# A change to a kernel

A Trainium2 kernel in raw Bass. Each change is traced through the code before it is run; then its result is given, and at the end why.

## The inputs

From the reference program:

~~~python
kernel_name = 'mk_cond_resid_d4_seqx_r8_14c954'
~~~

The reference program's inputs, by name, type and shape:

~~~text
x: float32 [32, 32, 512]
itok_Bx16_0_63: int32 [32, 16]
itok_B_207_1644: int32 [32]
itok_B_2_6: int32 [32]
itok_B_0_23: int32 [32]
itok_B_0_7: int32 [32]
L0_cond_Wq: float32 [4096, 512]
L0_cond_Wk: float32 [1024, 512]
L0_cond_Wv: float32 [1024, 512]
L0_cond_Wo: float32 [512, 4096]
L0_cond_q_norm_w: float32 [128]
L0_cond_k_norm_w: float32 [128]
L0_cond_k_cache: float32 [64, 32, 8, 128]
L0_cond_v_cache: float32 [64, 32, 8, 128]
L1_cond_W_gate: float32 [1376, 512]
L1_cond_W_up: float32 [1376, 512]
L1_cond_W_down: float32 [512, 1376]
L1_cond_A_gate: float32 [1, 16, 16, 512]
L1_cond_B_gate: float32 [1, 16, 1376, 16]
L1_cond_A_up: float32 [1, 16, 16, 512]
L1_cond_B_up: float32 [1, 16, 1376, 16]
L1_cond_A_down: float32 [1, 16, 16, 1376]
L1_cond_B_down: float32 [1, 16, 512, 16]
L2_cond_W: float32 [512, 512]
L2_cond_b: float32 [512]
L2_cond_lora_As: float32 [32, 512, 16]
L2_cond_lora_Bs: float32 [32, 16, 512]
L3_cond_W: float32 [512, 512]
L3_cond_Wr: float32 [8, 512]
L3_cond_A: float32 [8, 16, 512]
L3_cond_B: float32 [8, 512, 16]
~~~

## The kernel

This version passes the check below. Parts that the changes do not touch are left out, as marked.

~~~python
from contextlib import ExitStack
import numpy as np
import concourse.bass as bass
from concourse import mybir
from concourse.alu_op_type import AluOpType as ALU
ACT = mybir.ActivationFunctionType
AX = mybir.AxisListType
F32 = mybir.dt.float32
I32 = mybir.dt.int32
P = 128
B, S, HID = 32, 32, 512
TOK = B * S
TILES = TOK // P
SEQ_PER_TILE = P // S
KT = HID // P
D = 128
HQ, HK = 32, 8
REP = HQ // HK
HALVES = 2
HKH = HK // HALVES
HQH = HQ // HALVES
PAGES, PSIZE, NPP = 64, 32, 16
L = PSIZE * NPP
CHUNKS = L // P
KEYS = L + S
STEPS = HALVES * TILES
PAIRS = SEQ_PER_TILE * HKH
BLOCKS = REP * HKH // 4 + 2
SCALE = 1.0 / float(np.sqrt(D))
ATT_EPS = 1e-6
NEG = -1e30
BIG = 3.0e38
F = 1376
FT = -(-F // P)
FLAST = F - (FT - 1) * P
RANK = 16
SEQ_PER_GROUP = P // RANK
GROUPS = B // SEQ_PER_GROUP
GTOK = TOK // GROUPS
E3 = 8
AR = E3 * RANK + E3
NTOK = 512
PI = 3.14159265358979
PI_SAFE = float(np.nextafter(np.float32(np.pi), np.float32(0)))
# ... lines 45 to 47 left out
ROUND = 12582912.0
C_IDENT = 0
C_KEY = C_IDENT + P
C_FREQ = C_KEY + L
C_STEP = C_FREQ + D // 2
C_OWN = C_STEP + 1
C_EXPERT = C_OWN + GTOK
C_FIRST = C_EXPERT + E3
C_COLS = C_FIRST + E3
def constants():
    c = np.zeros((P, C_COLS), np.float32)
    row = np.arange(P)
    c[:, C_IDENT:C_IDENT + P] = np.eye(P)
    c[:, C_KEY:C_KEY + L] = np.arange(L)
    c[:, C_FREQ:C_FREQ + D // 2] = (1.0 / np.float32(10000.0) ** (
        np.arange(0, D, 2, dtype=np.float32) / np.float32(D))).astype(np.float32)
    c[:, C_STEP] = row % S
    c[:, C_OWN:C_OWN + GTOK] = row[:, None] // RANK == np.arange(GTOK)[None, :] // S
    c[:, C_EXPERT:C_EXPERT + E3] = np.arange(E3)
    c[:, C_FIRST:C_FIRST + E3] = E3 - np.arange(E3)
    return c
BANK_ORDER = [("block", 0), ("block", 1), ("block", 2), ("turn", 0), ("block", 3), ("turn", 1),
              ("block", 4), ("turn", 2), ("block", 5), ("turn", 3), ("turn", 4), ("out", 0)]
PROLOGUE_USES = 11
SC0 = 512 - L // 2
MM_BANKS = 3
def bank_use(what, n, tile=None, step=None, last=False):
    i = BANK_ORDER.index((what, n))
    if last:
        u = PROLOGUE_USES + len(BANK_ORDER) * (STEPS - 1)
        return u % MM_BANKS, u // MM_BANKS
    if tile is not None and isinstance(tile, int) and tile == 0:
        return i % MM_BANKS, i // MM_BANKS
    if step is None:
        step = tile - 1
    u = PROLOGUE_USES + i
    return u % MM_BANKS, u // MM_BANKS + (len(BANK_ORDER) // MM_BANKS) * step
def block_slots(n):
    return (2 * n, 2 * n + 1)
def turn_slot(m):
    return 2 * m + 5
def build(nc, t):
    with ExitStack() as whole:
        def sem(name):
            return whole.enter_context(nc.semaphore(name))
        def sb(scope, name, shape, dt=F32):
            return scope.enter_context(nc.sbuf_tensor(name, shape, dt))
        def ps(scope, name, shape, dt=F32):
            return scope.enter_context(nc.psum_tensor(name, shape, dt))
        ident = sb(whole, "ident", [P, P])
        own = sb(whole, "own", [P, GTOK])
        small = sb(whole, "small", [P, 2 * E3])
        ids = sb(whole, "ids", [1, 2 * B], I32)
        y = sb(whole, "y", [P, TILES, HID])
        att = ExitStack()
        wqkv = sb(att, "wqkv", [P, BLOCKS, KT, 512])
        wo = sb(att, "wo", [P, HQH, HID])
        xt = sb(att, "xt", [P, KT, P])
        qT = sb(att, "qT", [P, 2, HKH, SEQ_PER_TILE, P])
        kTn = sb(att, "kTn", [P, SEQ_PER_TILE, HKH * S])
        vN = sb(att, "vN", [P, 2, HKH, D])
        kc = sb(att, "kc", [P, 2, NPP + 1, HKH * PSIZE])
        vc = sb(att, "vc", [P, 2, CHUNKS, HKH * D])
        probs = sb(att, "probs", [P, 2, L + P])
        pT = sb(att, "pT", [P, 2, L])
        pT_own = sb(att, "pT_own", [P, SEQ_PER_TILE, 2, P])
        oT = sb(att, "oT", [P, HQH, P])
        mask = sb(att, "mask", [P, 2, KEYS])
        keyno = sb(att, "keyno", [P, L])
        rows = sb(att, "rows", [P, 80])
        seqlen_i = rows[:, 0:B].bitcast(I32)
        seqlen = rows[:, B:2 * B]
        minv, psum_, rinv = rows[:, 64:66], rows[:, 66:68], rows[:, 68:70]
        rows2 = sb(att, "rows2", [P, 16])
        ss, var, rstd, halfs = (rows2[:, 4 * j:4 * j + 4] for j in range(4))
        table = sb(att, "table", [B, NPP], I32)
        vrow = sb(att, "vrow", [P, HALVES * B, CHUNKS], I32)
        vrow_now = sb(att, "vrow_now", [P, 2, CHUNKS], I32)
        cosq = sb(att, "cosq", [P, TILES, D])
        sinq = sb(att, "sinq", [P, TILES, D])
        cosk = sb(att, "cosk", [P, TILES, D])
        sink = sb(att, "sink", [P, TILES, D])
        sq = sb(att, "sq", [P, 512])
        tq = sb(att, "tq", [P, 512])
        rc = sb(att, "rc", [P, 512])
        rs = sb(att, "rs", [P, 512])
        qn = sb(att, "qn", [P, 512])
        sc = ps(att, "sc", [P, 1024])
        pt_ps = ps(att, "pt_ps", [P, 1024])
        o_ps = ps(att, "o_ps", [P, 512])
        mm = ps(att, "mm", [P, MM_BANKS, 512])
        seqtok_i = sq[:, 0:TILES].bitcast(I32)
        pos = sq[:, TILES:2 * TILES]
        freq = sq[:, 64:128]
        step_ = sq[:, 128:129]
        wq_row, wk_row = sq[:, 129:129 + D], sq[:, 129 + D:129 + 2 * D]
        vpage_i = pT[:, 0, 0:B * CHUNKS].bitcast(I32)
        vpage = pT[:, 1, 0:B * CHUNKS]
        ang, turns, red, trig = tq, rc, rs, qn
        sin_t, cos_t = probs[:, 0, 0:512], probs[:, 1, 0:512]
        att.close()
        rest = ExitStack()
        b_gu = sb(rest, "b_gu", [P, GROUPS, 2, F])
        w_f0 = sb(rest, "w_f0", [P, 2, KT, P])
        sb(rest, "gap0", [P, 256])
        xA = sb(rest, "xA", [P, KT, TOK])
        act_t = sb(rest, "act_t", [P, FT, TOK])
        a_d = sb(rest, "a_d", [P, GROUPS, FT, SEQ_PER_GROUP * RANK])
# ... lines 156 to 174 left out
        def carve(n):
            a = off[0]
            off[0] += n
            return pool_[:, a:a + n]
# ... lines 179 to 184 left out
        b3 = carve(HID)
        lang_i = carve(TILES).bitcast(I32)
        assert off[0] <= 2 * GROUPS * F
        off[0] = 0
# ... lines 189 to 198 left out
        const_in = sem("const_in")
        setup_in = sem("setup_in")
        table_in = sem("table_in")
        xt_in = sem("xt_in")
        y_in = sem("y_in")
        w_in = [sem(f"w_in{n}") for n in range(BLOCKS)]
        wo_in = sem("wo_in")
        k_in = [sem(f"k_in{j}") for j in range(2)]
        v_in = [sem(f"v_in{j}") for j in range(2)]
        vrow_made = sem("vrow_made")
        zeroed = sem("zeroed")
        vrow_ready = sem("vrow_ready")
        setup_v = sem("setup_v")
        setup_a = sem("setup_a")
        tables_made = sem("tables_made")
        block_done = sem("block_done")
        squared = sem("squared")
        summed = sem("summed")
        var_made = sem("var_made")
        rstd_made = sem("rstd_made")
        scaled = sem("scaled")
        cos_done = sem("cos_done")
        sin_done = sem("sin_done")
        roped = sem("roped")
        turned = sem("turned")
        turn_read = sem("turn_read")
        own_k_in = sem("own_k_in")
        v_read = sem("v_read")
        bank_free = [sem(f"bank_free{j}") for j in range(MM_BANKS)]
        scored = sem("scored")
        new_masked = sem("new_masked")
# ... lines 230 to 280 left out
        def spread_group(raw, group, g, n):
            return (group.rearrange("p k (b r) -> p k b r", b=SEQ_PER_GROUP),
                    raw[:, SEQ_PER_GROUP * g:SEQ_PER_GROUP * (g + 1)].rearrange("p b (k r) -> p k b r", k=n))
        block = whole.enter_context(nc.Block())
        @block.sync
        def _(sp):
            def load_w(n, half):
                sp.dma_start(wqkv[:, n], t["wqkv"][half, n]).then_inc(w_in[n], 16)
            def load_wo(half):
                sp.dma_start(wo[:], t["wo"][half]).then_inc(wo_in, 16)
            def gather(b, half, parity):
                _, pages = nc.values_load_multi_w_load_instructions(
                    bass.at_runtime_partition(table[0:1, :], b), engines=(mybir.EngineType.SP,),
                    min_val=0, max_val=PAGES - 1,
                    skip_runtime_bounds_check_because="block tables hold page numbers")
                for j, page in enumerate(pages):
                    sp.dma_start(kc[:, parity, j, :],
                                 t["kcache"][half, bass.ds(page, 1)].rearrange("o d k -> (o d) k")
                                 ).then_inc(k_in[parity], 16)
            def gather_when_free(b, half, parity):
                sp.wait_ge(scored, HKH * (B * half + b - 1))
                gather(b, half, parity)
            def adapters(first, count, most):
                _, found = nc.values_load_multi_w_load_instructions(
                    ids[0:1, bass.ds(first, count)], engines=(mybir.EngineType.SP,), min_val=0, max_val=most,
                    skip_runtime_bounds_check_because="adapter numbers are below the adapters' count")
                return found
            sp.dma_start(table[:], t["table"]).then_inc(table_in, 16)
            sp.dma_start(xt[:], t["xt"][0]).then_inc(xt_in, 16)
            load_w(0, 0)
            sp.dma_start(ident[:], t["const"][:, C_IDENT:C_IDENT + P]).then_inc(ident_in, 16)
            sp.dma_start(keyno[:], t["const"][:, C_KEY:C_KEY + L]).then_inc(keyno_in, 16)
            for n in range(1, BLOCKS):
                load_w(n, 0)
# ... lines 315 to 318 left out
            sp.wait_ge(ids_in, 16)
            sp.dma_start(own[:], t["const"][:, C_OWN:C_OWN + GTOK]).then_inc(const_in, 16)
            sp.dma_start(small[:], t["const"][:, C_EXPERT:C_EXPERT + 2 * E3]).then_inc(const_in, 16)
            sp.dma_start(y[:], t["x"]).then_inc(y_in, 16)
            gather(1, 0, 1)
# ... lines 324 to 326 left out
            for n in range(BLOCKS):
                if n == 4:
                    gather_when_free(28, 0, 0)
                sp.wait_ge(block_done, BLOCKS * (TILES - 1) + n + 1)
                load_w(n, 1)
            for b in range(29, B):
# ... lines 333 to 337 left out
            with sp.Fori(1, B // 2 - 1) as pair:
                for j in range(2):
                    gather_when_free(2 * pair + j, 1, j)
            sp.wait_ge(turned, 5 * STEPS)
            with sp.Fori(0, GROUPS) as g:
                for j, r in enumerate(adapters(g * SEQ_PER_GROUP, SEQ_PER_GROUP, 15)):
# ... lines 344 to 347 left out
            def load_f(f, j):
                sp.dma_start(w_f[j][:].rearrange("p w k m -> p (w k m)"),
                             t["w_gu"][bass.ds(f, 1)].rearrange("o p c -> (o p) c")).then_inc(wf_in[j], 16)
            def spread_f(f, j, m):
                sp.dma_start(b_f[:, j, :, :, 0:m].rearrange("p g w m -> p (g w) m"),
                             b_gu[:, :, :, bass.ds(f * P, m)].rearrange("p g w m -> p (g w) m")
                             ).then_inc(bf_in[j], 16)
            sp.wait_ge(block_done, BLOCKS * STEPS)
            load_f(0, 0)
            load_f(1, 1)
# ... lines 358 to 364 left out
            spread_f(1, 1, P)
            sp.wait_ge(out_done, STEPS)
            sp.wait_ge(y_added, STEPS)
            sp.wait_ge(o_free, STEPS * PAIRS + 1)
            sp.dma_start(w_d[:], t["w_d"]).then_inc(wd_in, 16)
            def load_a_d(h):
                with sp.Fori(0, GROUPS // 2) as g:
                    for j, r in enumerate(adapters(g * SEQ_PER_GROUP + h * (B // 2), SEQ_PER_GROUP, 15)):
                        sp.dma_start(a_d_raw[:, bass.ds(g * SEQ_PER_GROUP + j, 1)].rearrange("p o c -> p (o c)"),
                                     t["a_d"][bass.ds(r, 1)].rearrange("o p c -> (o p) c")).then_inc(ad_in, 16)
# ... lines 375 to 381 left out
            def next_f(f, j, m):
                sp.wait_ge(gu_done, 4 * (f - 1))
                load_f(f, j)
                spread_f(f, j, m)
# ... lines 386 to 404 left out
                                 t["b2"][bass.ds(r, 1)].rearrange("o p c -> (o p) c")).then_inc(l23_in, 16)
            sp.dma_start(w3, t["w3"]).then_inc(l23_in, 16)
            sp.dma_start(ar3, t["ar3"]).then_inc(l23_in, 16)
            sp.dma_start(b3, t["b3"]).then_inc(l23_in, 16)
            sp.dma_start(lang_i, t["lang"]).then_inc(l23_in, 16)
            for tile in range(TILES):
                sp.wait_ge(res_made, tile + 1)
                sp.dma_start(t["out"][:, tile, :], res[:, tile, :]).then_inc(out_sent, 16)
            sp.wait_ge(out_sent, 16 * TILES)
        L23_ALL = 16 * (6 + B)
        @block.tensor
        def _(pe):
            def project(n, part, tile, half1):
                b, before = bank_use("block", n, tile=tile)
                if part == 0:
                    if n == 0:
                        pe.wait_ge(xt_in, 16 * (tile + 1))
                    pe.wait_ge(w_in[n], half1)
                    if not isinstance(before, int) or before > 0:
                        pe.wait_ge(bank_free[b], before)
                for k in (2 * part, 2 * part + 1):
                    last = nc.tensor.matmul(mm[:, b], xt[:, k], wqkv[:, n, k], start=(k == 0), stop=(k == KT - 1))
                if part == 1:
                    last.then_inc(block_done, 1)
            def turn(m, tile):
                b, before = bank_use("turn", m, tile=tile)
                pe.wait_ge(roped, 5 * tile + m + 1)
                pe.wait_ge(bank_free[b], before)
                for h in range(4):
                    last = nc.tensor.transpose(mm[:, b, h * P:(h + 1) * P], qn[:, h * P:(h + 1) * P], ident[:])
                last.then_inc(turned, 1)
            def scores(s, k, par):
                b, g = k // HKH, k % HKH
                pe.wait_ge(masked, PAIRS * s + k)
                if k == 0:
                    pe.wait_ge(turn_read, 5 * (s + 1))
                if g == 0:
                    pe.wait_ge(k_in[b % 2], 16 * NPP * (2 * s + b // 2 + 1))
                    pe.wait_ge(own_k_in, SEQ_PER_TILE * s + b + 1)
                q = qT[:, par, g, b, :]
                nc.tensor.matmul(sc[:, SC0:512], q, kc[:, b % 2, 0:NPP // 2, PSIZE * g:PSIZE * g + PSIZE],
                                 start=True, stop=True)
                nc.tensor.matmul(sc[:, 512:SC0 + KEYS], q, kc[:, b % 2, NPP // 2:NPP + 1, PSIZE * g:PSIZE * g + PSIZE],
                                 start=True, stop=True).then_inc(scored, 1)
            def turn_probs(s, k):
                pe.wait_ge(normed, PAIRS * s + k + 1)
                pe.wait_ge(pt_read, 2 * (PAIRS * s + k))
                for c in range(CHUNKS):
                    nc.tensor.transpose(pt_ps[:, c * P:(c + 1) * P], probs[:, k % 2, c * P:(c + 1) * P], ident[:])
                c0 = L - S * (k // HKH)
                nc.tensor.transpose(pt_ps[:, L:L + P], probs[:, k % 2, c0:c0 + P], ident[:]).then_inc(probs_turned, 1)
            def values(s, k, par):
                b, g = k // HKH, k % HKH
                pe.wait_ge(pt_read, 2 * (PAIRS * s + k + 1))
                pe.wait_ge(o_free, PAIRS * s + k + 1)
                if g == 0:
                    pe.wait_ge(v_in[b % 2], 16 * CHUNKS * (2 * s + b // 2 + 1))
                for c in range(CHUNKS):
                    nc.tensor.matmul(o_ps[:, 0:P], vc[:, b % 2, c, D * g:D * g + D],
                                     pT[:, k % 2, c * P:(c + 1) * P], start=(c == 0), stop=False)
                if k == 0:
                    pe.wait_ge(v_read, s + 1)
                nc.tensor.matmul(o_ps[:, 0:P], vN[:, par, g, :], pT_own[:, b, k % 2, :],
                                 start=False, stop=True).then_inc(pv_done, 1)
            def output(s, half1, last):
                b, before = bank_use("out", 0, step=s, last=last)
                pe.wait_ge(o_free, PAIRS * (s + 1) + 1)
                pe.wait_ge(wo_in, half1)
                pe.wait_ge(bank_free[b], before)
                for h in range(HQH):
                    mmul = nc.tensor.matmul(mm[:, b], oT[:, h, :], wo[:, h, :], start=(h == 0), stop=(h == HQH - 1))
                mmul.then_inc(out_done, 1)
            def step(s, par, last=False):
                for k in range(PAIRS):
                    if not last:
                        w_half = 16 * (1 + (s + 1) // TILES)
                        for m in range(5):
                            if turn_slot(m) == k:
                                turn(m, s + 1)
                        for n in range(BLOCKS):
                            if k in block_slots(n):
                                project(n, k - 2 * n, s + 1, w_half)
                    if k + 2 < PAIRS:
                        scores(s, k + 2, par)
                    elif not last:
                        scores(s + 1, k + 2 - PAIRS, 1 - par)
                    values(s, k, par)
                    if k + 1 < PAIRS:
                        turn_probs(s, k + 1)
                    elif not last:
                        turn_probs(s + 1, 0)
                output(s, 16 * (1 + s // TILES), last)
            pe.sem_inc(probs_turned, 2)
            pe.wait_ge(ident_in, 16)
            for what, n in BANK_ORDER[:PROLOGUE_USES]:
                if what == "block":
                    project(n, 0, 0, 16)
                    project(n, 1, 0, 16)
                else:
                    turn(n, 0)
            scores(0, 0, 0)
            scores(0, 1, 0)
            turn_probs(0, 0)
            with pe.Fori(0, STEPS // 2 - 1) as i:
                step(2 * i, 0)
                step(2 * i + 1, 1)
            step(STEPS - 2, 0)
            step(STEPS - 1, 1, last=True)
            pe.wait_ge(y_added, STEPS)
            for tile in range(TILES):
                for k in range(KT):
                    last = nc.tensor.transpose(bank[:, tile, k * P:(k + 1) * P], y[:, tile, k * P:(k + 1) * P], ident[:])
                last.then_inc(y_turned, 1)
            pe.wait_ge(agu_spread, 2 * GROUPS)
            pe.wait_ge(xa_made, TILES)
            for w in range(2):
                for g in range(GROUPS):
                    o = bank[:, 2 * w + g // 2, GTOK * (g % 2):GTOK * (g % 2) + GTOK]
                    for k in range(KT):
                        last = nc.tensor.matmul(o, a_gu[:, w, g, k, :],
                                                xA[:, k, GTOK * g:GTOK * (g + 1)], start=(k == 0), stop=(k == KT - 1))
                    if g % 2 == 1:
# ... lines 527 to 602 left out
            for tile in range(TILES):
                o = bank[:, tile // 3, AR * (tile % 3):AR * (tile % 3) + AR]
                for k in range(KT):
                    last = nc.tensor.matmul(o, xA[:, k, tile * P:(tile + 1) * P], ar3[:, k, :],
                                            start=(k == 0), stop=(k == KT - 1))
            last.then_inc(hr_done, 1)
            for tile in range(TILES):
                if tile >= 2:
                    pe.wait_ge(xnat_made, tile - 1)
                for k in range(KT):
                    last = nc.tensor.transpose(bank[:, 3 + tile % 2, k * P:(k + 1) * P], xA[:, k, tile * P:(tile + 1) * P], ident[:])
                last.then_inc(x_turned, 1)
            for h in range(2):
# ... lines 616 to 618 left out
                for tile in range(4 * h, 4 * h + 4):
                    last = nc.tensor.transpose(bank[:, 3 + h, P * (tile % 4):P * (tile % 4) + P], hg[:, tile, :], ident[:])
                last.then_inc(hg_turned, 1)
            for tile in range(TILES):
                o = bank[:, 5 + tile % 3, :]
                if tile >= 3:
                    pe.wait_ge(res_made, tile - 2)
                for k in range(KT):
                    nc.tensor.matmul(o, xA[:, k, tile * P:(tile + 1) * P], w3[:, k, :], start=(k == 0), stop=False)
                pe.wait_ge(hgt_made, tile // 4 + 1)
                nc.tensor.matmul(o, hgT[:, tile, :], b3, start=False, stop=True).then_inc(lin3_done, 1)
        @block.scalar
        def _(act):
            def square(n, tile):
                b, _ = bank_use("block", n, tile=tile)
                act.wait_ge(block_done, BLOCKS * tile + n + 1)
                i = 5 * tile + n
                act.wait_ge(summed, i)
                nc.scalar.activation(sq[:], mm[:, b], ACT.Square).then_inc(squared, 1)
            def read_v(tile, par):
                b, _ = bank_use("block", 5, tile=tile)
                act.wait_ge(block_done, BLOCKS * tile + 6)
                r = nc.scalar.copy(vN[:, par].rearrange("p g d -> p (g d)"), mm[:, b])
                r.then_inc(v_read, 1)
                act.wait_ge(v_read, tile + 1)
                act.sem_inc(bank_free[b], 1)
            def read_turned(m, tile, par):
                b, _ = bank_use("turn", m, tile=tile)
                act.wait_ge(turned, 5 * tile + m + 1)
                if m < 4:
                    nc.scalar.copy(qT[:, par, m].rearrange("p b (h t) -> p b h t", h=REP),
                                   mm[:, b].rearrange("p (h b t) -> p b h t", h=REP, b=SEQ_PER_TILE)
                                   ).then_inc(turn_read, 1)
                else:
                    if not isinstance(tile, int) or tile > 0:
                        act.wait_ge(own_k_in, SEQ_PER_TILE * tile)
                    nc.scalar.copy(kTn[:].rearrange("p b (g t) -> p b g t", g=HKH),
                                   mm[:, b].rearrange("p (g b t) -> p b g t", g=HKH, b=SEQ_PER_TILE)
                                   ).then_inc(turn_read, 1)
                act.wait_ge(turn_read, 5 * tile + m + 1)
                act.sem_inc(bank_free[b], 1)
            def place_own_keys(tile, b):
                if b == 0:
                    act.wait_ge(turn_read, 5 * tile + 5)
                if not (isinstance(tile, int) and tile == 0 and b < 2):
                    act.wait_ge(scored, HKH * (SEQ_PER_TILE * tile + b - 1))
                nc.scalar.copy(kc[:, b % 2, NPP, :], kTn[:, b]).then_inc(own_k_in, 1)
            def exps(s, k):
                act.wait_ge(masked, PAIRS * s + k + 1)
                nc.scalar.activation(probs[:, k % 2, 0:KEYS], probs[:, k % 2, 0:KEYS], ACT.Exp, bias=minv[:, k % 2:k % 2 + 1],
                                     scale=-1.0, accum_out=psum_[:, k % 2:k % 2 + 1]).then_inc(exped, 1)
            def read_o(s, k):
                b, g = k // HKH, k % HKH
                act.wait_ge(pv_done, PAIRS * s + k + 1)
                if k == 0:
                    act.wait_ge(oT_free, s + 1)
                nc.scalar.copy(oT[:, REP * g:REP * g + REP, S * b:S * b + S],
                               o_ps[:, 0:P].rearrange("p (h t) -> p h t", h=REP)).then_inc(o_free, 1)
            def read_pt(s, k):
                act.wait_ge(probs_turned, 2 + PAIRS * s + k + 1)
                b = k // HKH
                nc.scalar.copy(pT_own[S * b:S * b + S, b, k % 2, :], pt_ps[S * b:S * b + S, L:L + P]).then_inc(pt_read, 1)
                nc.scalar.copy(pT[:, k % 2], pt_ps[:, 0:L]).then_inc(pt_read, 1)
            def load_xt(tile):
                act.wait_ge(block_done, BLOCKS * tile)
                act.dma_start(xt[:], t["xt"][bass.ds(tile % TILES, 1)].rearrange("o p k t -> (o p) k t")
                              ).then_inc(xt_in, 16)
            def step(s, par, last=False, load=True):
                for k in range(PAIRS):
                    if not last:
                        for m in range(5):
                            if turn_slot(m) == k:
                                read_turned(m, s + 1, 1 - par)
                        for n in range(BLOCKS):
                            if k == block_slots(n)[1]:
                                if n < 5:
                                    square(n, s + 1)
                                else:
                                    read_v(s + 1, 1 - par)
                    if k in (2, 6):
                        place_own_keys(s, 2 + k // 6)
                    if k in (13, 15) and not last:
                        place_own_keys(s + 1, k // 15)
                    if k + 2 < PAIRS:
                        exps(s, k + 2)
                    elif not last:
                        exps(s + 1, k + 2 - PAIRS)
                    read_o(s, k)
                    if k + 1 < PAIRS:
                        read_pt(s, k + 1)
                    elif not last:
                        read_pt(s + 1, 0)
                    if k == 12 and load:
                        load_xt(s + 2)
            act.sem_inc(o_free, 1)
            act.sem_inc(oT_free, 1)
            act.dma_start(seqlen_i, t["seqlen"]).then_inc(setup_in, 16)
            act.dma_start(seqtok_i, t["seqtok"]).then_inc(setup_in, 16)
            act.dma_start(sq[:, 64:64 + D // 2 + 1], t["const"][:, C_FREQ:C_FREQ + D // 2 + 1]).then_inc(setup_in, 16)
            act.dma_start(vpage_i, t["vpages"]).then_inc(setup_in, 16)
            act.dma_start(wq_row, t["qnorm"]).then_inc(setup_in, 16)
            act.dma_start(wk_row, t["knorm"]).then_inc(setup_in, 16)
            act.wait_ge(setup_v, 15)
            nc.scalar.activation(sin_t, red[:], ACT.Sin).then_inc(setup_a, 1)
            act.wait_ge(setup_v, 22)
            nc.scalar.activation(cos_t, trig[:], ACT.Sin).then_inc(setup_a, 1)
            act.wait_ge(zeroed, 3)
            act.wait_ge(tables_made, 1)
            for what, n in BANK_ORDER[:PROLOGUE_USES]:
                if what == "turn":
                    read_turned(n, 0, 0)
                elif n < 5:
                    square(n, 0)
                else:
                    read_v(0, 0)
            place_own_keys(0, 0)
            place_own_keys(0, 1)
            load_xt(1)
            exps(0, 0)
            exps(0, 1)
            read_pt(0, 0)
            with act.Fori(0, STEPS // 2 - 1) as i:
                step(2 * i, 0)
                step(2 * i + 1, 1)
            step(STEPS - 2, 0, load=False)
            step(STEPS - 1, 1, last=True, load=False)
            for tile in range(0, TILES, 2):
                act.wait_ge(y_turned, tile + 1)
                nc.scalar.copy(xA[:, :, tile * P:(tile + 1) * P],
                               bank[:, tile].rearrange("p (k t) -> p k t", k=KT)).then_inc(xa_made, 1)
            def silu(f, j, m):
                for n in range(2):
                    act.wait_ge(gu_done, 4 * f + 2 * n + 1)
                    i = 2 * f + n
                    if not isinstance(f, int) or i >= 2:
                        act.wait_ge(act_made, i - 1)
                    nc.scalar.activation(gated[0:m, n, :], bank[0:m, 4 * j + n, :], ACT.Silu).then_inc(silu_done, 1)
# ... lines 756 to 761 left out
            for tile in range(TILES):
                act.wait_ge(x_turned, tile + 1)
                nc.scalar.copy(xnat[:, tile, :], bank[:, 3 + tile % 2, :]).then_inc(xnat_made, 1)
            act.wait_ge(rv, 12)
            nc.scalar.activation(route1[3], route1[2], ACT.Exp).then_inc(ratio_done, 1)
            for h in range(2):
                act.wait_ge(hg_turned, h + 1)
                nc.scalar.copy(hgT[:, 4 * h:4 * h + 4, :], bank[:, 3 + h].rearrange("p (t c) -> p t c", t=4)).then_inc(hgt_made, 1)
        @block.vector
        def _(dve):
            def norm_rows(n, tile):
                b, _ = bank_use("block", n, tile=tile)
                i = 5 * tile + n
                dve.wait_ge(squared, i + 1)
                nc.vector.tensor_reduce(ss, sq[:].rearrange("p (h d) -> p h d", h=4), AX.X, ALU.add).then_inc(summed, 1)
                dve.wait_ge(summed, i + 1)
                nc.vector.tensor_scalar(var, ss, 1.0 / D, ATT_EPS, ALU.mult, ALU.add).then_inc(var_made, 1)
            def scale_rows(n, tile):
                b, _ = bank_use("block", n, tile=tile)
                i = 5 * tile + n
                dve.wait_ge(rstd_made, i + 1)
                dve.wait_ge(sin_done, i)
                dve.wait_ge(cos_done, i)
                nc.vector.tensor_tensor(tq[:].rearrange("p (h d) -> p h d", h=4),
                                        mm[:, b].rearrange("p (h d) -> p h d", h=4),
                                        rstd.unsqueeze(2).to_broadcast([P, 4, D]), ALU.mult).then_inc(scaled, 1)
                dve.wait_ge(scaled, i + 1)
                dve.sem_inc(bank_free[b], 1)
            def rope_cos(n, tile):
                i = 5 * tile + n
                dve.wait_ge(roped, i)
                tab = (cosq if n < 4 else cosk)[:, bass.ds(tile % TILES, 1), :].to_broadcast([P, 4, D])
                nc.vector.tensor_tensor(rc[:].rearrange("p (h d) -> p h d", h=4),
                                        tq[:].rearrange("p (h d) -> p h d", h=4), tab, ALU.mult).then_inc(cos_done, 1)
            def make_mask(tile, b):
                i = SEQ_PER_TILE * tile + b
                col = seqlen[:, bass.ds((SEQ_PER_TILE * tile + b) % B, 1)]
                nc.vector.tensor_scalar(mask[:, b % 2, 0:L], keyno[:], col, NEG, ALU.is_ge, ALU.mult).then_inc(mask_made, 1)
            def mask_scores(s, k):
                b = k // HKH
                dve.wait_ge(scored, PAIRS * s + k + 1)
                if k % HKH == 0:
                    dve.wait_ge(mask_made, SEQ_PER_TILE * s + b + 1)
                dve.wait_ge(probs_turned, PAIRS * s + k + 1)
                dve.sem_inc(vector_went_on, 1)
                nc.vector.tensor_tensor_reduce(out=probs[:, k % 2, 0:KEYS], in0=sc[:, SC0:SC0 + KEYS], in1=mask[:, b % 2],
                                               scale=-SCALE, scalar=BIG, op0=ALU.add, op1=ALU.min,
                                               accum_out=minv[:, k % 2:k % 2 + 1]).then_inc(masked, 1)
            def norm_probs(s, k):
                dve.wait_ge(exped, PAIRS * s + k + 1)
                nc.vector.reciprocal(rinv[:, k % 2:k % 2 + 1], psum_[:, k % 2:k % 2 + 1]).then_inc(inverted, 1)
                dve.wait_ge(inverted, PAIRS * s + k + 1)
                nc.vector.tensor_scalar(probs[:, k % 2, 0:KEYS], probs[:, k % 2, 0:KEYS], rinv[:, k % 2:k % 2 + 1], None,
                                        ALU.mult).then_inc(normed, 1)
            def add_y(s, last):
                b, _ = bank_use("out", 0, step=s, last=last)
                dve.wait_ge(out_done, s + 1)
                dve.sem_inc(oT_free, 1)
                yt = y[:, bass.ds(s % TILES, 1), :].rearrange("p o h -> p (o h)")
                nc.vector.tensor_tensor(yt, mm[:, b], yt, ALU.add).then_inc(y_added, 1)
                dve.wait_ge(y_added, s + 1)
                dve.sem_inc(bank_free[b], 1)
            def step(s, par, last=False, first=False):
                for k in range(PAIRS):
                    if k + 1 < PAIRS:
                        norm_probs(s, k + 1)
                    elif not last:
                        norm_probs(s + 1, 0)
                    if k + 2 < PAIRS:
                        mask_scores(s, k + 2)
                    elif not last:
                        mask_scores(s + 1, k + 2 - PAIRS)
                    if not last:
                        for n in range(5):
                            if k == 2 * n + 1:
                                norm_rows(n, s + 1)
                            if k == 2 * n + 2:
                                scale_rows(n, s + 1)
                                rope_cos(n, s + 1)
                    if (k + 2) % HKH == 0:
                        b = (k + 2) // HKH + 1
                        if b < SEQ_PER_TILE:
                            dve.wait_ge(masked, PAIRS * s + k + 2)
                            make_mask(s, b)
                        elif not last:
                            dve.wait_ge(masked, PAIRS * s + k + 2)
                            make_mask(s + 1, b - SEQ_PER_TILE)
                add_y(s, last)
            n_setup = [0]
            def chain(ins):
                n_setup[0] += 1
                ins.then_inc(setup_v, 1)
                dve.wait_ge(setup_v, n_setup[0])
            dve.wait_ge(setup_in, 16 * 6)
            chain(nc.vector.tensor_copy(vpage, vpage_i))
            chain(nc.vector.tensor_scalar(vpage, vpage, float(PSIZE), step_, ALU.mult, ALU.add))
            for half in range(HALVES):
                chain(nc.vector.tensor_scalar(vrow[:, B * half:B * (half + 1)].rearrange("p b c -> p (b c)"), vpage,
                                              float(half * PAGES * PSIZE), None, ALU.add))
            dve.sem_inc(vrow_made, 1)
            chain(nc.vector.tensor_copy(seqlen, seqlen_i))
            chain(nc.vector.tensor_copy(pos, seqtok_i))
            chain(nc.vector.tensor_scalar(pos, pos, step_, None, ALU.add))
            halfd = D // 2
            a3, t3 = (x[:].rearrange("p (t f) -> p t f", t=TILES) for x in (ang, turns))
            chain(nc.vector.tensor_tensor(a3, pos.unsqueeze(2).to_broadcast([P, TILES, halfd]),
                                          freq.unsqueeze(1).to_broadcast([P, TILES, halfd]), ALU.mult))
            def reduce_angle(dst, quarter):
                chain(nc.vector.tensor_scalar(turns[:], ang[:], 1.0 / (2.0 * PI), quarter, ALU.mult, ALU.add))
                chain(nc.vector.tensor_scalar(turns[:], turns[:], ROUND, -ROUND, ALU.add, ALU.add))
                src = ang
                for part in (TWO_PI_1, TWO_PI_2, TWO_PI_3):
                    chain(nc.vector.scalar_tensor_tensor(out=dst[:], in0=turns[:], scalar=-part, in1=src[:],
                                                         op0=ALU.mult, op1=ALU.add))
                    src = dst
                chain(nc.vector.tensor_scalar(dst[:], dst[:], 2 * PI * quarter, PI_SAFE, ALU.add, ALU.min))
                chain(nc.vector.tensor_scalar(dst[:], dst[:], -PI_SAFE, None, ALU.max))
# ... lines 879 to 882 left out
            s3, c3 = (x.rearrange("p (t f) -> p t f", t=TILES) for x in (sin_t, cos_t))
            for ctab, stab, w in ((cosq, sinq, wq_row), (cosk, sink, wk_row)):
                lo = w[:, 0:halfd].unsqueeze(1).to_broadcast([P, TILES, halfd])
                hi = w[:, halfd:D].unsqueeze(1).to_broadcast([P, TILES, halfd])
# ... lines 887 to 894 left out
            dve.wait_ge(zeroed, 3)
            make_mask(0, 0)
            make_mask(0, 1)
            for n in range(5):
                norm_rows(n, 0)
                scale_rows(n, 0)
                rope_cos(n, 0)
            mask_scores(0, 0)
            norm_probs(0, 0)
            mask_scores(0, 1)
            dve.wait_ge(const_in, 16 * 2)
            dve.wait_ge(y_in, 16)
            with dve.Fori(0, STEPS // 2 - 1) as i:
                step(2 * i, 0)
                step(2 * i + 1, 1)
            step(STEPS - 2, 0)
            step(STEPS - 1, 1, last=True)
            for tile in range(1, TILES, 2):
                dve.wait_ge(y_turned, tile + 1)
                nc.vector.tensor_copy(xA[:, :, tile * P:(tile + 1) * P],
                                      bank[:, tile].rearrange("p (k t) -> p k t", k=KT)).then_inc(xa_made, 1)
            own2 = own[:].unsqueeze(1).to_broadcast([P, 2, GTOK])
            def keep_own(i, src, dst, scale, done, made):
                dve.wait_ge(done, i)
                nc.vector.scalar_tensor_tensor(out=dst.rearrange("p (g t) -> p g t", g=2),
                                               in0=src.rearrange("p (g t) -> p g t", g=2), scalar=scale, in1=own2,
                                               op0=ALU.mult, op1=ALU.mult).then_inc(made, 1)
            for w in range(2):
                for h in range(2):
                    keep_own(2 * w + h + 1, bank[:, 2 * w + h, :], low[:, w, NTOK * h:NTOK * (h + 1)], 0.5,
                             low_done, low_made)
            def gate_times_up(f, j, m):
                for n in range(2):
                    dve.wait_ge(gu_done, 4 * f + 2 * n + 2)
                    dve.wait_ge(silu_done, 2 * f + n + 1)
                    nc.vector.tensor_tensor(act_t[0:m, bass.ds(f, 1), NTOK * n:NTOK * (n + 1)].rearrange("p o t -> p (o t)"),
                                            gated[0:m, n, :], bank[0:m, 4 * j + 2 + n, :], ALU.mult).then_inc(act_made, 1)
# ... lines 932 to 958 left out
            def link(ins):
                n_rv[0] += 1
                ins.then_inc(rv, 1)
                dve.wait_ge(rv, n_rv[0])
            def over_e(v):
                return v.unsqueeze(2).to_broadcast([P, TILES, E3])
            def over_t(v):
                return v.unsqueeze(1).to_broadcast([P, TILES, E3])
# ... lines 967 to 978 left out
            def pick(out, values_, top):
                link(nc.vector.tensor_tensor(eq, values_, over_e(top), ALU.is_equal))
                link(nc.vector.tensor_tensor(eq, eq, over_t(firstness), ALU.mult))
                link(nc.vector.tensor_reduce(first, eq, AX.X, ALU.max))
                link(nc.vector.tensor_tensor(out, eq, over_e(first), ALU.is_equal))
# ... lines 984 to 1010 left out
        def _(pool):
            def root(i):
                pool.wait_ge(var_made, i + 1)
                nc.gpsimd.tensor_tensor(rstd, var, halfs, ALU.pow).then_inc(rstd_made, 1)
            def rope_sin(n, tile):
                i = 5 * tile + n
                half = D // 2
                pool.wait_ge(scaled, i + 1)
                pool.wait_ge(roped, i)
                pool.sem_inc(pool_went_on, 1)
                stab = sinq if n < 4 else sink
# ... lines 1022 to 1030 left out
                pool.wait_ge(turned, i)
                nc.gpsimd.tensor_tensor(qn[:], rc[:], rs[:], ALU.add).then_inc(roped, 1)
            def gather_v(c, parity):
                if isinstance(c, int) and c < 2:
                    nc.gpsimd.tensor_copy(vrow_now[:, parity], vrow[:, c]).then_inc(vrow_ready, 1)
                else:
                    pool.wait_ge(pv_done, HKH * (c - 1))
                    pool.wait_ge(v_in[parity], 16 * CHUNKS * ((c - parity) // 2) if isinstance(c, int) else
                                 8 * CHUNKS * (c - parity))
                    pool.sem_inc(pool_went_on, 1)
# ... lines 1041 to 1082 left out
def kernel(**inputs):
# ... lines 1084 to 1089 left out
    def by_k(w):
        return w.T.reshape(-1, P, w.shape[0]).transpose(1, 0, 2)
    wq, wk, wv, wo = (a["L0_cond_" + n] for n in ("Wq", "Wk", "Wv", "Wo"))
    wqkv = _np.stack([_np.stack(
        [by_k(wq[h * HQH * D + n * 512:h * HQH * D + (n + 1) * 512]) for n in range(4)]
        + [by_k(w[h * HKH * D:(h + 1) * HKH * D]) for w in (wk, wv)]) for h in range(HALVES)])
    f_pad = FT * P - F
    def rows_f(w):
        w = _np.pad(w, ((0, f_pad), (0, 0)))
        return w.reshape(FT, P, KT, P).transpose(0, 3, 2, 1)
    def low_rank(w, n):
        return w.reshape(w.shape[0], RANK, n, P).transpose(0, 3, 2, 1).reshape(w.shape[0], P, n * RANK)
# ... lines 1102 to 1138 left out
    t = {k[3:]: nc.dram_tensor(k, v.shape, _mybir.dt.from_np(v.dtype), kind="ExternalInput").ap()
         for k, v in arrays.items()}
    t["out"] = nc.dram_tensor("out", (P, TILES, HID), F32, kind="ExternalOutput").ap()
# ... lines 1142 to 1145 left out
~~~

## The check

Each version is built for the chip and then run in the instruction-level simulator with its race detector on. The run must end, and the outputs must be finite and agree with the reference within bounds. A version can fail by a data race, a semaphore race, a deadlock, NaN or inf, wrong values, a read of memory that it has not written, or a refusal by the build. The simulator fills memory that was never written with NaN and refuses most reads of bytes that still belong to an earlier tile.

## Change 1, to the kernel above

~~~diff
--- before.py
+++ after.py
@@ -6,6 +6,7 @@
 ACT = mybir.ActivationFunctionType
 AX = mybir.AxisListType
 F32 = mybir.dt.float32
+F32R = mybir.dt.float32r
 I32 = mybir.dt.int32
 P = 128
 B, S, HID = 32, 32, 512
@@ -127,20 +128,25 @@
         sinq = sb(att, "sinq", [P, TILES, D])
         cosk = sb(att, "cosk", [P, TILES, D])
         sink = sb(att, "sink", [P, TILES, D])
-        sq = sb(att, "sq", [P, 512])
         tq = sb(att, "tq", [P, 512])
         rc = sb(att, "rc", [P, 512])
+        sq = rc
         rs = sb(att, "rs", [P, 512])
         qn = sb(att, "qn", [P, 512])
+        xt_hi = sb(att, "xt_hi", [P, KT, P], F32R)
+        xt_lo = sb(att, "xt_lo", [P, KT, P], F32R)
+        w_hi = sb(att, "w_hi", [P, 2, 512], F32R)
+        w_lo = sb(att, "w_lo", [P, 2, 512], F32R)
         sc = ps(att, "sc", [P, 1024])
         pt_ps = ps(att, "pt_ps", [P, 1024])
         o_ps = ps(att, "o_ps", [P, 512])
         mm = ps(att, "mm", [P, MM_BANKS, 512])
-        seqtok_i = sq[:, 0:TILES].bitcast(I32)
-        pos = sq[:, TILES:2 * TILES]
-        freq = sq[:, 64:128]
-        step_ = sq[:, 128:129]
-        wq_row, wk_row = sq[:, 129:129 + D], sq[:, 129 + D:129 + 2 * D]
+        spare = pT[:, 0, B * CHUNKS:L]
+        seqtok_i = spare[:, 0:TILES].bitcast(I32)
+        pos = spare[:, TILES:2 * TILES]
+        freq = spare[:, 16:16 + D // 2]
+        step_ = spare[:, 80:81]
+        wq_row, wk_row = spare[:, 81:81 + D], spare[:, 81 + D:81 + 2 * D]
         vpage_i = pT[:, 0, 0:B * CHUNKS].bitcast(I32)
         vpage = pT[:, 1, 0:B * CHUNKS]
         ang, turns, red, trig = tq, rc, rs, qn
@@ -212,6 +218,11 @@
         setup_a = sem("setup_a")
         tables_made = sem("tables_made")
         block_done = sem("block_done")
+        xt_hi_made = sem("xt_hi_made")
+        xt_lo_made = sem("xt_lo_made")
+        w_hi_made = sem("w_hi_made")
+        w_lo_made = sem("w_lo_made")
+        w_used = sem("w_used")
         squared = sem("squared")
         summed = sem("summed")
         var_made = sem("var_made")
@@ -414,18 +425,30 @@
         L23_ALL = 16 * (6 + B)
         @block.tensor
         def _(pe):
-            def project(n, part, tile, half1):
+            def project_first(n):
+                b, before = bank_use("block", n, tile=0)
+                if n == 0:
+                    pe.wait_ge(xt_in, 16)
+                pe.wait_ge(w_in[n], 16)
+                if before > 0:
+                    pe.wait_ge(bank_free[b], before)
+                for k in range(KT):
+                    last = nc.tensor.matmul(mm[:, b], xt[:, k], wqkv[:, n, k], start=(k == 0), stop=(k == KT - 1))
+                last.then_inc(block_done, 1)
+            def project(n, part, tile):
                 b, before = bank_use("block", n, tile=tile)
                 if part == 0:
                     if n == 0:
-                        pe.wait_ge(xt_in, 16 * (tile + 1))
-                    pe.wait_ge(w_in[n], half1)
-                    if not isinstance(before, int) or before > 0:
-                        pe.wait_ge(bank_free[b], before)
+                        pe.wait_ge(xt_lo_made, tile)
+                    pe.wait_ge(bank_free[b], before)
                 for k in (2 * part, 2 * part + 1):
-                    last = nc.tensor.matmul(mm[:, b], xt[:, k], wqkv[:, n, k], start=(k == 0), stop=(k == KT - 1))
-                if part == 1:
-                    last.then_inc(block_done, 1)
+                    i = BLOCKS * KT * (tile - 1) + KT * n + k
+                    pe.wait_ge(w_hi_made, i + 1)
+                    nc.tensor.matmul(mm[:, b], xt_lo[:, k], w_hi[:, k % 2], start=(k == 0), stop=False)
+                    nc.tensor.matmul(mm[:, b], xt_hi[:, k], w_hi[:, k % 2], start=False, stop=False)
+                    pe.wait_ge(w_lo_made, i + 1)
+                    nc.tensor.matmul(mm[:, b], xt_hi[:, k], w_lo[:, k % 2], start=False,
+                                     stop=(k == KT - 1)).then_inc(block_done if k == KT - 1 else w_used, 1)
             def turn(m, tile):
                 b, before = bank_use("turn", m, tile=tile)
                 pe.wait_ge(roped, 5 * tile + m + 1)
@@ -477,13 +500,12 @@
             def step(s, par, last=False):
                 for k in range(PAIRS):
                     if not last:
-                        w_half = 16 * (1 + (s + 1) // TILES)
                         for m in range(5):
                             if turn_slot(m) == k:
                                 turn(m, s + 1)
                         for n in range(BLOCKS):
                             if k in block_slots(n):
-                                project(n, k - 2 * n, s + 1, w_half)
+                                project(n, k - 2 * n, s + 1)
                     if k + 2 < PAIRS:
                         scores(s, k + 2, par)
                     elif not last:
@@ -498,8 +520,7 @@
             pe.wait_ge(ident_in, 16)
             for what, n in BANK_ORDER[:PROLOGUE_USES]:
                 if what == "block":
-                    project(n, 0, 0, 16)
-                    project(n, 1, 0, 16)
+                    project_first(n)
                 else:
                     turn(n, 0)
             scores(0, 0, 0)
@@ -634,6 +655,7 @@
                 act.wait_ge(block_done, BLOCKS * tile + n + 1)
                 i = 5 * tile + n
                 act.wait_ge(summed, i)
+                act.wait_ge(roped, i)
                 nc.scalar.activation(sq[:], mm[:, b], ACT.Square).then_inc(squared, 1)
             def read_v(tile, par):
                 b, _ = bank_use("block", 5, tile=tile)
@@ -680,11 +702,38 @@
                 nc.scalar.copy(pT_own[S * b:S * b + S, b, k % 2, :], pt_ps[S * b:S * b + S, L:L + P]).then_inc(pt_read, 1)
                 nc.scalar.copy(pT[:, k % 2], pt_ps[:, 0:L]).then_inc(pt_read, 1)
             def load_xt(tile):
-                act.wait_ge(block_done, BLOCKS * tile)
+                if isinstance(tile, int) and tile == 1:
+                    act.wait_ge(block_done, BLOCKS)
+                else:
+                    act.wait_ge(xt_lo_made, tile - 1)
                 act.dma_start(xt[:], t["xt"][bass.ds(tile % TILES, 1)].rearrange("o p k t -> (o p) k t")
                               ).then_inc(xt_in, 16)
+            def split_xt(tile):
+                act.wait_ge(xt_in, 16 * (tile + 1))
+                act.wait_ge(block_done, BLOCKS * tile)
+                nc.scalar.copy(xt_hi[:].rearrange("p k t -> p (k t)"), xt[:].rearrange("p k t -> p (k t)")
+                               ).then_inc(xt_hi_made, 1)
+            def split_w(part, tile):
+                n = part // 2
+                if part % 2 == 0:
+                    act.wait_ge(w_in[n], 16 * (1 + tile // TILES))
+                for k in (2 * (part % 2), 2 * (part % 2) + 1):
+                    used = (KT - 1) * (BLOCKS * (tile - 1) + n)
+                    if k == 1:
+                        act.wait_ge(block_done, BLOCKS * tile + n)
+                    elif k >= 2:
+                        act.wait_ge(w_used, used + k - 1)
+                    elif not isinstance(used, int) or used > 0:
+                        act.wait_ge(w_used, used)
+                    nc.scalar.copy(w_hi[:, k % 2], wqkv[:, n, k]).then_inc(w_hi_made, 1)
             def step(s, par, last=False, load=True):
                 for k in range(PAIRS):
+                    if not last and k + 1 < 2 * BLOCKS:
+                        split_w(k + 1, s + 1)
+                    if load and k == 13:
+                        split_w(0, s + 2)
+                    if load and k == 15:
+                        split_xt(s + 2)
                     if not last:
                         for m in range(5):
                             if turn_slot(m) == k:
@@ -714,7 +763,7 @@
             act.sem_inc(oT_free, 1)
             act.dma_start(seqlen_i, t["seqlen"]).then_inc(setup_in, 16)
             act.dma_start(seqtok_i, t["seqtok"]).then_inc(setup_in, 16)
-            act.dma_start(sq[:, 64:64 + D // 2 + 1], t["const"][:, C_FREQ:C_FREQ + D // 2 + 1]).then_inc(setup_in, 16)
+            act.dma_start(spare[:, 16:16 + D // 2 + 1], t["const"][:, C_FREQ:C_FREQ + D // 2 + 1]).then_inc(setup_in, 16)
             act.dma_start(vpage_i, t["vpages"]).then_inc(setup_in, 16)
             act.dma_start(wq_row, t["qnorm"]).then_inc(setup_in, 16)
             act.dma_start(wk_row, t["knorm"]).then_inc(setup_in, 16)
@@ -734,6 +783,8 @@
             place_own_keys(0, 0)
             place_own_keys(0, 1)
             load_xt(1)
+            split_w(0, 1)
+            split_xt(1)
             exps(0, 0)
             exps(0, 1)
             read_pt(0, 0)
@@ -821,16 +872,36 @@
                 nc.vector.tensor_tensor(yt, mm[:, b], yt, ALU.add).then_inc(y_added, 1)
                 dve.wait_ge(y_added, s + 1)
                 dve.sem_inc(bank_free[b], 1)
-            def step(s, par, last=False, first=False):
+            def split_xt(tile):
+                dve.wait_ge(xt_hi_made, tile)
+                nc.vector.tensor_tensor(xt_lo[:].rearrange("p k t -> p (k t)"), xt[:].rearrange("p k t -> p (k t)"),
+                                        xt_hi[:].rearrange("p k t -> p (k t)").bitcast(F32), ALU.subtract
+                                        ).then_inc(xt_lo_made, 1)
+            def split_w(part, h, tile):
+                n, k = part // 2, 2 * (part % 2) + h
+                i = BLOCKS * KT * (tile - 1) + KT * n + k
+                dve.wait_ge(w_hi_made, i + 1)
+                nc.vector.tensor_tensor(w_lo[:, k % 2], wqkv[:, n, k], w_hi[:, k % 2].bitcast(F32),
+                                        ALU.subtract).then_inc(w_lo_made, 1)
+            def split_in_slot(s, k, h, last, load):
+                if not last and k + 1 < 2 * BLOCKS:
+                    split_w(k + 1, h, s + 1)
+                if load and k == 13:
+                    split_w(0, h, s + 2)
+            def step(s, par, last=False, load=True):
                 for k in range(PAIRS):
                     if k + 1 < PAIRS:
                         norm_probs(s, k + 1)
                     elif not last:
                         norm_probs(s + 1, 0)
+                    split_in_slot(s, k, 0, last, load)
                     if k + 2 < PAIRS:
                         mask_scores(s, k + 2)
                     elif not last:
                         mask_scores(s + 1, k + 2 - PAIRS)
+                    split_in_slot(s, k, 1, last, load)
+                    if load and k == 15:
+                        split_xt(s + 2)
                     if not last:
                         for n in range(5):
                             if k == 2 * n + 1:
@@ -904,11 +975,14 @@
             mask_scores(0, 1)
             dve.wait_ge(const_in, 16 * 2)
             dve.wait_ge(y_in, 16)
+            split_w(0, 0, 1)
+            split_w(0, 1, 1)
+            split_xt(1)
             with dve.Fori(0, STEPS // 2 - 1) as i:
                 step(2 * i, 0)
                 step(2 * i + 1, 1)
-            step(STEPS - 2, 0)
-            step(STEPS - 1, 1, last=True)
+            step(STEPS - 2, 0, load=False)
+            step(STEPS - 1, 1, last=True, load=False)
             for tile in range(1, TILES, 2):
                 dve.wait_ge(y_turned, tile + 1)
                 nc.vector.tensor_copy(xA[:, :, tile * P:(tile + 1) * P],
~~~

### Trace

1. Hunks in order.
- `F32R` is added.
- `sq` loses its buffer and becomes `rc`. `xt_hi`, `xt_lo`, `w_hi`, `w_lo` (float32r) are new. The setup rows move from `sq` to `spare = pT[:, 0, 128:512]`.
- Five semaphores: `xt_hi_made`, `xt_lo_made`, `w_hi_made`, `w_lo_made`, `w_used`.
- PE: tile 0 uses `project_first` in fp32. Later tiles use three float32r matmuls per k; `w_half` goes.
- ACT: `square` also waits `roped`. `load_xt` waits `xt_lo_made`. `split_xt` and `split_w` are added in slots and prologue, and one setup DMA is redirected.
- DVE: `split_xt`, `split_w`, `split_in_slot`; the prologue and the last two steps change.

2. Space, per partition in words. Whole scope: 128+256+16+64+4096 = 4560. Old att: 12288+8192+512+4096+512+1024+4352+4096+1280+1024+1024+2048+1088+512+96+280+4096+2560 = 49080. The old total is 53640 words, 214560 bytes. This exceeds 208 KiB (212992) yet is passing code, so the builder's limit here lies above that figure. The change adds 512+512+1024+1024-512 = 2560 words, giving 224800 bytes against 229376 active. It fits the active size with 4576 bytes over; the exact reserve is not printed.

3. Do the `rest` overlays now hit live data? `b_gu`, `w_f0`, `gap0` take 11008+1024+256 = 12288 words, exactly `wqkv`, whose place is unchanged. Only the tail after `sink` moves. The printed overlay loads come after `turned >= 5*STEPS` or `block_done >= BLOCKS*STEPS`. The last turn follows block 5 on PE, and the Trainium skill's TensorE page has matmuls completing in program order. PE has by then waited on every `w_lo_made`, so all split buffers, and `tq`, `rc`, `rs`, `qn`, are dead. The rest layout is partly left out.

4. `spare` bounds: `seqtok_i` 0:8, `pos` 8:16, `freq` 16:80, `step_` 80, `wq_row` 81:209, `wk_row` 209:337, within 384. The frequency DMA writes 16:81, 65 columns as before. `vpage_i` and `vpage` do not overlap it. The first later write to `pT` is `read_pt(0, 0)`, after `act.wait_ge(tables_made, 1)`, the wait that formerly protected these rows in `sq`. The table-making lines are partly left out.

5. Is `sq = rc` ordered? `square(i)` waits `roped >= i`, so pool's read of `rc` for i-1 is done. `norm_rows(i)` reads `sq` and waits `summed`; only then does `rope_cos(i)` on DVE write `rc`. The setup use as `turns` ends before `tables_made`. No unordered pair appears.

6. Does the new `roped` wait deadlock the prologue? `square(2)` needs `roped` 2, so pool's i=1 needs `turned` 1. PE runs blocks 0, 1, 2, then `turn(0)`, whose bank 0 is freed by `scale_rows(0)`; none of that needs ACT beyond squares 0 and 1. `square(3)` needs `turn(1)`, bank 2, freed by scaling block 2. `square(4)` needs `turn(2)`; block 4 ahead of it on PE needs bank 0 at 2, given by `read_turned(0)`, which precedes `square(3)` on ACT. The chain runs.

7. In a middle step: `square(n)` sits in ACT slot 2n+1 and needs pool n-1, which needs `turn(n-2)`, PE slot 2(n-2)+5 = 2n+1, placed ahead of that slot's project. DVE scales n-1 in slot 2n. `read_turned(n-2)` on ACT already waits for the same turn. Pool's loop is left out. A `gather_v` ahead of the rope would wait on `pv_done`, and values of slot 2n+1 need `pt_read` and `o_free` from ACT slot 2n only, so that placement would not close a cycle either.

8. Do the `w_hi`/`w_lo` counts match? k=0,1,2 increment `w_used`, k=3 `block_done`. Before overwriting slot 0 for a new block, `used = 3*(6*(tile-1)+n)` covers the prior block's k=2. Slot 1 waits `block_done >= 6*tile+n`, the prior block's k=3. k=2 waits `used+1` and k=3 `used+2`, hence k=0 and k=1. Tile 1, n=0: `used` is 0 and k=1 waits `block_done` 6, satisfied by the prologue. DVE writes `w_lo` after `w_hi_made >= i+1`, so it inherits those waits. The increment is on the third matmul, the last reader, so both parts are released.

9. Progress: part k+1 is made in slot k, and PE uses part k in slot k. In ACT slot 2n, k=2 waits for PE's k=0 of block n, made one slot earlier. DVE's h=1 split precedes its row work and needs only ACT's copy. Part 0 of tile s+2 is made at slot 13, after project ends in slot 11. The last prefetch is s=13 for tile 15; step 14 makes parts 1 to 11 and `load=False` stops further ones. Counts close.

10. Second half weights: `split_w(0, 8)` in step 6 slot 13 waits `w_in[0] >= 32`. SP issues that load after `block_done >= 43`, step 6 slot 1. Before `load_w(4, 1)` it waits `scored >= 108`, reached by PE slot 9 of step 6. ACT asks for block 4 only in slot 7 of step 7. `block_done` also implies that ACT's and DVE's reads of the old block ended.

11. `xt`: `load_xt(tile)` waits `xt_lo_made >= tile-1`, which follows the hi copy, so both readers of `xt` are done; `load_xt(1)` waits `block_done` 6. `split_xt(tile)` waits `xt_in >= 16*(tile+1)` and `block_done >= 6*tile`, so PE has finished the old `xt_hi` and `xt_lo`. PE waits `xt_lo_made >= tile` at block 0. DMA counts reach full multiples with one transfer in flight.

12. Legality and numbers: float32r matmuls write one fp32 bank of 512 columns. `start` is set only on the first of twelve matmuls, and other groups between parts use other banks. Operands are written as float32r by ACT and DVE, and DVE reads hi through `bitcast(F32)`, with equal start partitions. hi*hi + lo*hi + hi*lo drops only lo*lo. The Trainium skill does not give float32r's mantissa, so rounding in the copy remains the numeric uncertainty.

13. No fault follows from the printed lines. The riskiest access is ACT writing `sq` over `rc`, closed by `act.wait_ge(roped, i)`. Residual risks are the SBUF reserve, the unseen overlay and float32r rounding. The forecast is a pass.

Verdict before the run: it passes the check (chance of passing: 78 in 100).

### Result

The version passed the check.

## Why change 1 passed

A near version read memory that it had not written, or went out of bounds:

~~~text
RuntimeError: Attempt to read data for sbuf tensor vrow_now (id: 33) accessed memory that's potentially conflicting with
  - a_gu (line 95, 
~~~

From that version to this one:

~~~diff
--- before.py
+++ after.py
@@ -105,8 +105,4 @@
         wo = sb(att, "wo", [P, HQH, HID])
         xt = sb(att, "xt", [P, KT, P])
-        xt_hi = sb(att, "xt_hi", [P, KT, P], F32R)
-        xt_lo = sb(att, "xt_lo", [P, KT, P], F32R)
-        w_hi = sb(att, "w_hi", [P, 2, 512], F32R)
-        w_lo = sb(att, "w_lo", [P, 2, 512], F32R)
         qT = sb(att, "qT", [P, 2, HKH, SEQ_PER_TILE, P])
         kTn = sb(att, "kTn", [P, SEQ_PER_TILE, HKH * S])
@@ -138,4 +134,8 @@
         rs = sb(att, "rs", [P, 512])
         qn = sb(att, "qn", [P, 512])
+        xt_hi = sb(att, "xt_hi", [P, KT, P], F32R)
+        xt_lo = sb(att, "xt_lo", [P, KT, P], F32R)
+        w_hi = sb(att, "w_hi", [P, 2, 512], F32R)
+        w_lo = sb(att, "w_lo", [P, 2, 512], F32R)
         sc = ps(att, "sc", [P, 1024])
         pt_ps = ps(att, "pt_ps", [P, 1024])
~~~

It holds because the change leaves `vrow_now` at its old address. `att.close()` frees the attention buffers, and the `rest` tensors are then laid over the same bytes by declaration order, so an overlay is safe only where the attention tensor beneath it is dead.

The passing version declares `xt_hi`, `xt_lo`, `w_hi` and `w_lo` after `qn`, and the removed `sq` stood after `sink`. Both places come later than `vrow_now`, so only `tq`, `rc`, `rs` and `qn` move.

The near version declared the four right after `xt`. That pushes every later attention tensor up by 512+512+1024+1024 = 3072 words, 12288 bytes per partition. The message names the result: a read of `vrow_now` met bytes conflicting with `a_gu`. The two hunks between the versions move only these four lines, so the moved address is the cause.

The writer of `a_gu` is not printed. It is likely the spread counted by `agu_spread`, fed by the adapter loop behind `sp.wait_ge(turned, 5 * STEPS)`, and it can run while `vrow_now` is still in use for the last V gathers. That wait shows the projections and turns finished, not the gathers. The loop's body, the place of `a_gu` and part of `gather_v` are left out.

In the passing version the same wait suffices for the split buffers and `qn`, since the last `turn` is itself the last read of `qn` and follows the split buffers' last matmuls on PE. The rule comes from the code and the message.

The trace in hindsight. The forecast was right. Step 3 decided it: "Only the tail after `sink` moves" is the fact that the near version violated. It asked the overlay question but did not name `vrow_now` or `a_gu`, and step 13 ranked `sq` over `rc` as the riskiest access instead; that access is closed by `act.wait_ge(roped, i)`, as stated. The pass settles, for this build and this check, the space doubt of step 2 (224800 bytes) and the float32r rounding doubt of step 12. Step 3 rested partly on the left-out `rest` layout, step 4 on the left-out table lines, and step 7 on left-out Pool code. Behaviour on a chip: not run.

To carry over. When buffers are added to a scope whose space a later scope reuses, check which existing tensors the declaration position shifts, and whether the waits before each overlay's load cover the last read of every tensor now beneath it.
